# A change to a kernel

A Trainium2 kernel in raw Bass. Each change is traced through the code before it is run; then its result is given, and at the end why.

## The inputs

From the reference program:

~~~python
kernel_name = 'mk_macaron_d1_jaxref_r8_a5b7fc'
~~~

The reference program's inputs, by name, type and shape:

~~~text
L0_attn_x: float32 [1, 1024, 256]
L0_attn_Wq: float32 [256, 256]
L0_attn_Wk: float32 [256, 256]
L0_attn_Wv: float32 [256, 256]
L0_attn_Wo: float32 [256, 256]
L0_attn_norm_w: float32 [256]
L0_ffn_gate_w: float32 [16, 256]
L0_ffn_sgate_w: float32 [1, 256]
L0_ffn_w13: float32 [16, 352, 256]
L0_ffn_w2: float32 [16, 256, 176]
L0_ffn_shared_gate_up_w: float32 [1408, 256]
L0_ffn_shared_down_w: float32 [256, 704]
~~~

## The kernel

This version passes the check below. Parts that the changes do not touch are left out, as marked.

~~~python
from contextlib import ExitStack
import numpy as np
import concourse.bass as bass
from concourse import mybir
F32 = mybir.dt.float32
I32 = mybir.dt.int32
ALU = mybir.AluOpType
ACT = mybir.ActivationFunctionType
AX = mybir.AxisListType
P = 128
N = 1024
D = 256
KD = D // P
NT = N // P
HALF = 512
NE, TOPK = 16, 4
FE, FS = 176, 704
KE = FE // 2
KR = 96
NC = NE + 1
CH = 64
NH = 2
LN_EPS, RMS_EPS = 1e-5, 1e-6
TL = (TOPK * N + NE * (P - 1)) // P
SLOTS = TL * P
R_CF, R_ID, ROW = D, D + NE, D + NE + 4
NA = 2
NX, NY = 3, 4
NJ = 6
LAST = FS - (NJ - 1) * P
UNITS = 2 * NJ
FRONT = UNITS - 2
SHARED = NT + NT // 2
C_ID, C_TRI, C_LE, C_SE, C_ST, C_SLOT, C_TILE = 0, 128, 384, 512, 640, 768, 768 + TL
C_ALL = C_TILE + TL
I_TOK, I_DUMP = 0, NT
I_ALL = NT + TL
def spread(a, axis, n):
    a = a.unsqueeze(axis)
    shape = list(a.shape)
    shape[axis] = n
    return a.broadcast_to(shape)
def macaron(nc, x, w13, w2, wsh1, wsh2, wgate, wkqv, woT, normw, consts, iconsts, out):
    ctx = ExitStack()
    def sb(name, shape, dt=F32):
        return ctx.enter_context(nc.sbuf_tensor(name, shape, dt))
    def sem(name):
        return ctx.enter_context(nc.semaphore(name))
    with ctx:
        ps = ctx.enter_context(nc.psum_tensor("ps", [P, 8, HALF], F32))
        slots_dram = nc.dram_tensor("slots", [SLOTS, ROW], F32, kind="Internal").ap()
        sums_dram = [[nc.dram_tensor(f"sums{f}_{a}", [N + P, D], F32, kind="Internal").ap() for a in range(NA)]
                     for f in range(2)]
        cst = sb("cst", [P, C_ALL])
        ics = sb("ics", [P, I_ALL], I32)
        X = sb("X", [P, NT, D])
        XR = sb("XR", [P, NT, ROW])
        XT = sb("XT", [P, KD, N])
        W13 = sb("W13", [P, NE, KD, 2 * FE])
        W2 = sb("W2", [KR, NE, 2, D])
        WS1 = sb("WS1", [P, KD, 2 * NJ - 1, P])
        WS2 = sb("WS2", [P, NJ, D])
        WG = sb("WG", [P, KD, NC])
        WA = sb("WA", [P, KD, 3 * D])
        WO = sb("WO", [P, NH, D])
        nw = sb("nw", [P, NH])
        eps_ln = sb("eps_ln", [P, 1])
        eps_rms = sb("eps_rms", [P, 1])
        one = sb("one", [P, 1])
        ones = sb("ones", [P, P])
        zeros = sb("zeros", [P, ROW])
# ... lines 72 to 94 left out
        cmp = sb("cmp", [P, TL, NE])
        v1 = sb("v1", [P, TL])
        v2 = sb("v2", [P, TL])
        valid = sb("valid", [P, TL], I32)
        tab = sb("tab", [P, TL], I32)
        idx = sb("idx", [P, TL], I32)
        ar = sb("ar", [P, 6 * N])
        def area(at, n):
            return ar[:, at:at + n]
        Sg = [area(h * HALF, HALF) for h in range(2)]
        Hs = [area((2 + h) * HALF, HALF) for h in range(2)]
        xt = [area(2048 + h * D, D) for h in range(2)]
        sg = [area(2560 + h * FE, FE) for h in range(2)]
        hm = [area(2560 + (2 + h) * FE, FE) for h in range(2)]
        ht = [ar[0:KE, 3264 + h * D:3264 + (h + 1) * D] for h in range(2)]
        xs_all = sb("xs", [P, NX * ROW])
        xs = [xs_all[:, i * ROW:(i + 1) * ROW] for i in range(NX)]
        ys = [area(3776 + i * D, D) for i in range(NY)]
        back = sb("back", [P, NT, D])
        acb = [back[:, i * 2 * NA:(i + 1) * 2 * NA, :].rearrange("p (a t) n -> p a t n", a=NA) for i in range(2)]
        A = area(0, 2 * N).rearrange("p (h n) -> p h n", h=NH)
        K = area(2 * N, 2 * N).rearrange("p (h n) -> p h n", h=NH)
        Q = area(4 * N, 2 * N).rearrange("p (h n) -> p h n", h=NH)
        E1 = sb("E1", [P, NH, N])
        V = back
        steps = sb("steps", [P, D])
        Kg = [sb(f"Kg{p}", [P, NH, P]) for p in range(2)]
        Qd = [sb(f"Qd{p}", [P, NH, P]) for p in range(4)]
        Kt = [sb(f"Kt{p}", [P, D]) for p in range(2)]
        U = [xs_all[:, i * D:(i + 1) * D].rearrange("p (h n) -> p h n", h=NH) for i in range(2)]
        ST = [sb(f"ST{i}", [P, NH, P]) for i in range(3)]
        lf = sb("lf", [P, NH, NT])
        ls = sb("ls", [P, NH, NT])
        lm = sb("lm", [P, NH, NT])
        G = sb("G", [P, NH, NT])
        SM = [sb(f"SM{p}", [P, NH * P]) for p in range(3)]
        OT = [sb(f"OT{p}", [P, NH, P]) for p in range(4)]
        Os = [cmp[:, p * 16:(p + 1) * 16, :].rearrange("p t e -> p (t e)").rearrange("p (h n) -> p h n", h=NH) for p in range(2)]
        rl = sb("rl", [P, NT])
        rr = sb("rr", [P, NT])
        ident = cst[:, C_ID:C_ID + P]
        tri2 = cst[:, C_TRI:C_TRI + NH * P].bitcast(I32)
        minus_later = cst[:, C_LE:C_LE + P]
        scan_e = cst[:, C_SE:C_SE + P]
        scan_t = cst[:, C_ST:C_ST + P]
        slot_no = cst[:, C_SLOT:C_SLOT + TL]
        tile_no = cst[:, C_TILE:C_TILE + TL]
        token_no = ics[:, I_TOK:I_TOK + NT]
        dump_no = ics[:, I_DUMP:I_DUMP + TL]
        s_x = [sem(f"s_x{q}") for q in range(4)]
        s_cst, s_ics, s_wg, s_ws, s_ws2, s_we, s_wa, s_fill, s_zero, s_zero2, s_out = (
            sem(n) for n in "s_cst s_ics s_wg s_ws s_ws2 s_we s_wa s_fill s_zero s_zero2 s_out".split())
        s_set, s_ids = sem("s_set"), sem("s_ids")
        s_mv, s_ln, s_rs, s_xn, s_tp, s_xc = (sem(n) for n in "s_mv s_ln s_rs s_xn s_tp s_xc".split())
        s_lg, s_lgc, s_ex, s_sgx, s_sel, s_rank, s_pos, s_disp, s_tab, s_chain = (
            sem(n) for n in "s_lg s_lgc s_ex s_sgx s_sel s_rank s_pos s_disp s_tab s_chain".split())
        s_ug, s_uu, s_usi, s_uh, s_u2, s_xsh = (sem(n) for n in "s_ug s_uu s_usi s_uh s_u2 s_xsh".split())
        s_xs = [sem(f"s_xs{i}") for i in range(NX)]
        s_tx, s_xtc, s_l1, s_sil, s_hm, s_ht, s_htc, s_l2, s_y = (
            sem(n) for n in "s_tx s_xtc s_l1 s_sil s_hm s_ht s_htc s_l2 s_y".split())
        s_sum = [sem(f"s_sum{a}") for a in range(NA)]
        s_acb = [sem(f"s_acb{i}") for i in range(2)]
        s_tmp, s_xu = sem("s_tmp"), sem("s_xu")
        a_kp, a_qp, a_sk, a_s2, a_sq, a_q, a_wo = (sem("a_" + n) for n in "kp qp sk s2 sq q wo".split())
        a_steps, a_L, a_K, a_A, a_e = (sem("a_" + n) for n in "steps L K A e".split())
# ... lines 160 to 162 left out
        block = ctx.enter_context(nc.Block())
        def wait(eng, s, v):
            if v > 0:
                eng.wait_ge(s, v)
        def half(h):
            return slice(h * HALF, (h + 1) * HALF)
        def tok(t):
            return slice(t * P, (t + 1) * P)
        def quarter(q):
            return slice(q * D, (q + 1) * D)
        def t_bank(c, t):
            return (t % 2, 6 + t % 2, 3)[c]
        B_KT, B_SC, B_KV, B_Y = 4, 5, 6, 7
        def rates_to(c, t):
            return NT // 2 * c + (t // 2 + 1 if c < 2 else t + 1)
        def ups(f, u):
            return (NJ - 1) * (2 * f + u // NJ) + min(u % NJ + 1, NJ - 1)
        def shared_to(f, t):
            return SHARED * f + (t if t < NT // 2 else t + NT // 2) + 1
        def turns_of(a):
            return len(range(a, TL, NA))
        @block.sync
        def _(sp):
            def load_x(q):
                sp.dma_start(X[:, 2 * q:2 * q + 2, :], x[:, 2 * q:2 * q + 2, :]).then_inc(s_x[q], 16)
            load_x(0)
            load_x(1)
            sp.dma_start(cst[:, :], consts).then_inc(s_cst, 16)
            sp.dma_start(WG[:, :, :], wgate).then_inc(s_wg, 16)
            load_x(2)
            load_x(3)
            sp.dma_start(ics[:, :], iconsts).then_inc(s_ics, 16)
            sp.dma_start(WS1[:, :, 0:4, :], wsh1[:, :, 0:4, :]).then_inc(s_ws, 16)
            sp.dma_start(WS2[:, 0:2, :], wsh2[:, 0:2, :]).then_inc(s_ws, 16)
            sp.wait_ge(s_set, 1)
            sp.dma_start(slots_dram.rearrange("(t p) n -> p t n", p=P), spread(zeros[:, :], 1, TL)).then_inc(s_fill, 16)
            sp.dma_start(WS1[:, :, 4:, :], wsh1[:, :, 4:, :]).then_inc(s_ws2, 16)
            sp.dma_start(WS2[:, 2:, :], wsh2[:, 2:, :]).then_inc(s_ws2, 16)
            for e in range(0, NE, 4):
                sp.dma_start(W13[:, e:e + 4, :, :], w13[e:e + 4].rearrange("e k p n -> p e k n")).then_inc(s_we, 16)
            sp.dma_start(W2[:, :, :, :], w2.rearrange("e c p n -> p e c n")).then_inc(s_we, 16)
            for a in range(NA):
                sp.dma_start(sums_dram[0][a][:, :].rearrange("(t p) n -> p t n", p=P),
                             spread(zeros[:, 0:D], 1, NT + 1)).then_inc(s_zero, 16)
            def meanwhile(i):
                if i < KD:
                    sp.dma_start(WA[:, i, :], wkqv[:, i, :]).then_inc(s_wa, 16)
                elif i == KD:
                    sp.dma_start(WO[:, :, :], woT).then_inc(s_wa, 16)
                elif i == KD + 1:
                    sp.dma_start(nw[:, :], normw).then_inc(s_wa, 16)
                elif i < KD + 2 + NA * (NT + 1):
                    a, t = divmod(i - KD - 2, NT + 1)
                    sp.dma_start(sums_dram[1][a][tok(t), :], zeros[:, 0:D]).then_inc(s_zero2, 16)
            for f in range(2):
                sp.wait_ge(s_disp, 16 * NT * TOPK * (f + 1))
                for i in range(TL):
                    wait(sp, s_hm, TL * f + i - NX + 1)
                    sp.dma_start(xs[i % NX], slots_dram[tok(i), :]).then_inc(s_xs[i % NX], 16)
                    if f == 0 and i >= NX:
                        meanwhile(i - NX)
                for a in range(NA):
                    sp.wait_ge(s_sum[a], 16 * turns_of(a) * (f + 1))
                for q in range(NT // 2):
                    wait(sp, s_xu, NT * 2 * f + 2 * q - 2 if q >= 2 else 0)
                    for a in range(NA):
                        rows = sums_dram[f][a][2 * q * P:(2 * q + 2) * P, :].rearrange("(t p) n -> p t n", p=P)
                        sp.dma_start(acb[q % 2][:, a, :, :], rows).then_inc(s_acb[q % 2], 16)
            for t in range(NT):
                sp.wait_ge(s_xu, 2 * NT + t + 1)
                sp.dma_start(out[tok(t), :], X[:, t, :]).then_inc(s_out, 16)
            sp.wait_ge(s_out, 16 * NT)
        @block.tensor
        def _(pe):
            def keep_warm(n, bank):
                for _ in range(n):
                    pe.matmul(ps[:, bank, :], warm[:, 0:P], warm[:, :], start=True, stop=True)
            def turned(c, t):
                pe.wait_ge(s_xn, NT * c + t + 1)
                wait(pe, s_xc, NT * c + t - (1 if c < 2 else 0))
                for k in range(KD):
                    mm = pe.transpose(ps[:, t_bank(c, t), k * P:(k + 1) * P], XR[:, t, k * P:(k + 1) * P], ident)
                mm.then_inc(s_tp, 1)
            def logits(f, t):
                pe.wait_ge(s_xc, NT * 2 * f + t + 1)
                for k in range(KD):
                    mm = pe.matmul(ps[:, 2, t * NC:(t + 1) * NC], XT[:, k, tok(t)], WG[:, k, :], start=k == 0, stop=k == KD - 1)
                if t == NT - 1:
                    mm.then_inc(s_lg, 1)
            def ranks(f):
                pe.wait_ge(s_sel, f + 1)
                pe.matmul(ps[:, 3, 0:NT * NE], ones[:, :], upto[:, :, :].rearrange("p e t -> p t e"), start=True, stop=False)
                pe.matmul(ps[:, 3, 0:NT * NE], minus_later, gt[:, :, :].rearrange("p t e -> p (t e)"), start=False, stop=True)
                pe.matmul(ps[:, 3, NT * NE:NT * NE + NE], ones[:, :], upto[:, :, NT - 1], start=True, stop=True).then_inc(s_rank, 1)
            def unit_in(f, u):
                h, j = u // NJ, u % NJ
                if u == 0:
                    pe.wait_ge(s_ws, 32)
                if u == 2:
                    pe.wait_ge(s_ws2, 32)
                wait(pe, s_uh, UNITS * f + u - 1)
                last = j == NJ - 1
                for k in range(KD):
# ... lines 266 to 273 left out
            def unit_out(f, u):
                h, j = u // NJ, u % NJ
                if u == 0:
                    pe.wait_ge(s_xc, NT * (2 * f + 1))
                if u == NJ:
                    pe.wait_ge(s_pos, f + 1)
                if u == FRONT:
                    pe.wait_ge(s_y, TL * (f + 1))
                first, done = j == 0 or u == FRONT, j == NJ - 1 or u == FRONT - 1
                pe.wait_ge(s_uh, UNITS * f + u + 1)
                rows = slice(0, LAST if j == NJ - 1 else P)
                for i in range(4):
                    mm = pe.matmul(ps[:, 2 * h + i // 2, i % 2 * D:(i % 2 + 1) * D], Hs[u % 2][rows, tok(i)], WS2[rows, j, :],
                                   start=first and i % 2 == 0, stop=done, skip_group_check=True)
                mm.then_inc(s_u2, 1)
            def slot_turn(f, i):
                pe.wait_ge(s_xs[i % NX], 16 * (len(range(i % NX, TL, NX)) * f + i // NX + 1))
                if i < 2:
                    pe.wait_ge(s_xsh, SHARED * f + NT // 2)
                wait(pe, s_xtc, TL * f + i - 1)
                for k in range(KD):
                    mm = pe.transpose(ps[:, i % 2, k * P:(k + 1) * P], xs[i % NX][:, k * P:(k + 1) * P], ident)
                mm.then_inc(s_tx, 1)
            def slot_in(f, i, e):
                if i == 0:
                    pe.wait_ge(s_we, 80)
                pe.wait_ge(s_xtc, TL * f + i + 1)
                if i < 2:
                    pe.wait_ge(s_uh, UNITS * f + FRONT)
                else:
                    pe.wait_ge(s_hm, TL * f + i - 1)
                for k in range(KD):
                    w = W13[:, bass.ds(e, 1), k, :].rearrange("p a n -> p (a n)")
                    mm = pe.matmul(ps[:, 4 + i % 2, 0:2 * FE], xt[i % 2][:, k * P:(k + 1) * P], w, start=k == 0, stop=k == KD - 1)
                mm.then_inc(s_l1, 1)
            def slot_hidden(f, i):
                pe.wait_ge(s_hm, TL * f + i + 1)
                wait(pe, s_htc, TL * f + i - 1)
                for c in range(2):
                    mm = pe.transpose(ps[0:KE, 6 + i % 2, c * P:(c + 1) * P], hm[i % 2][:, c * KE:(c + 1) * KE], ident)
                mm.then_inc(s_ht, 1)
            def slot_out(f, i, e):
                if i < 2:
                    pe.wait_ge(s_xsh, SHARED * f + NT)
                wait(pe, s_y, TL * f + i - 1)
                pe.wait_ge(s_htc, TL * f + i + 1)
                for c in range(2):
                    w = W2[0:KE, bass.ds(e, 1), c, :].rearrange("p a n -> p (a n)")
                    mm = pe.matmul(ps[:, 2 + i % 2, 0:D], ht[i % 2][:, c * P:(c + 1) * P], w, start=c == 0, stop=c == 1)
                mm.then_inc(s_l2, 1)
            def expert(i):
                return nc.values_load(tab[0:1, i:i + 1], engines=[mybir.EngineType.PE], min_val=0, max_val=NE - 1,
                                      skip_runtime_bounds_check_because="a count of tiles, held at the last expert's number")
            def ffn(f):
                if f == 0:
                    pe.wait_ge(s_cst, 16)
                    pe.wait_ge(s_wg, 16)
                    for t in range(NT + 1):
                        if t < NT:
                            turned(0, t)
                        if t > 0:
                            logits(0, t - 1)
                unit_in(f, 0)
                ranks(f)
                unit_in(f, 1)
                unit_out(f, 0)
                for u in range(2, FRONT):
                    unit_in(f, u)
                    unit_out(f, u - 1)
                unit_out(f, FRONT - 1)
                if f == 1:
                    keep_warm(8, 6)
                pe.wait_ge(s_tab, f + 1)
                slot_turn(f, 0)
                e = [None] * TL
                e[0] = expert(0)
                for i in range(TL + 2):
                    if i < TL:
                        slot_in(f, i, e[i])
                    if i + 1 < TL:
                        slot_turn(f, i + 1)
                    if i >= 2:
                        slot_out(f, i - 2, e[i - 2])
                    if i + 1 < TL:
                        e[i + 1] = expert(i + 1)
                    if 1 <= i <= TL:
                        slot_hidden(f, i - 1)
                unit_in(f, FRONT)
                for u in range(FRONT + 1, UNITS):
                    unit_in(f, u)
                    unit_out(f, u - 1)
                unit_out(f, UNITS - 1)
            def attention():
                pe.wait_ge(s_wa, 64)
                def project(h, e, cols, bank, done):
                    for k in range(KD):
                        mm = pe.matmul(ps[:, bank + 2 * h + e, :], WA[:, k, cols + e * P:cols + (e + 1) * P], XT[:, k, half(h)],
                                       start=k == 0, stop=k == KD - 1)
                    mm.then_inc(done, 1)
                def keys_in(h):
                    pe.wait_ge(s_xc, NT + 4 * h + 4)
                    for e in range(NH):
                        project(h, e, 0, 0, a_kp)
                def query_in(h, e):
                    project(h, e, D, 4, a_qp)
# ... lines 379 to 400 left out
                def turn_k(t):
                    pe.wait_ge(a_kg, t + 1)
                    wait(pe, a_kt, t)
                    for h in range(NH):
                        mm = pe.transpose(ps[:, B_KT, h * P:(h + 1) * P], Kg[t % 2][:, h, :], ident)
                    mm.then_inc(a_c, 1)
                def scores(t):
                    pe.wait_ge(a_qk, t + 1)
                    wait(pe, a_sm, t)
                    for h in range(NH):
                        mm = pe.matmul(ps[:, B_SC, h * P:(h + 1) * P], Kg[t % 2][:, h, :], Qd[t % 4][:, h, :], start=True, stop=True)
                    mm.then_inc(a_sc, 1)
# ... lines 413 to 469 left out
        def _(act):
            chain = [0]
            def rates(c, t, n):
                some = slice(t, t + n)
                act.wait_ge(s_mv, NT * c + t + n)
                act.activation(lnv[:, some], mv[:, some, 1], ACT.Ln, bias=eps_ln[:, :]).then_inc(s_ln, 1)
                act.wait_ge(s_ln, rates_to(c, t))
                act.activation(rstd[:, some], lnv[:, some], ACT.Exp, scale=-0.5).then_inc(s_rs, 1)
            def copied(c, t):
                act.wait_ge(s_tp, NT * c + t + 1)
                src = ps[:, t_bank(c, t), 0:D].rearrange("p (k n) -> p k n", k=KD)
                act.activation(XT[:, :, tok(t)], src, ACT.Copy).then_inc(s_xc, 1)
            def norm(c):
                rates(c, 0, 2)
                for q in range(1, 4):
                    copied(c, 2 * q - 2)
                    copied(c, 2 * q - 1)
                    rates(c, 2 * q, 2)
                if c > 0:
                    act.preload_act_table(ACT.Sigmoid)
                for t in range(NT - 2, NT):
                    copied(c, t)
            def router(f):
                act.wait_ge(s_lgc, f + 1)
                act.activation(ex[:, :, :], lg[:, :, :], ACT.Exp).then_inc(s_ex, 1)
                sgate = ps[:, 2, 0:NT * NC].rearrange("p (t c) -> p t c", c=NC)[:, :, NE]
                act.activation(sgt[:, :], sgate, ACT.Exp, scale=-1.0).then_inc(s_sgx, 1)
            def unit(f, u):
                act.wait_ge(s_ug, UNITS * f + u + 1)
                wait(act, s_uh, UNITS * f + u - 1)
                rows = slice(0, LAST if u % NJ == NJ - 1 else P)
                act.activation(Sg[u % 2][rows, :], ps[rows, 4 + u % 2, :], ACT.Silu).then_inc(s_usi, 1)
            def slots(f):
                def turned(i):
                    act.wait_ge(s_tx, TL * f + i + 1)
                    wait(act, s_l1, TL * f + i - 1)
                    act.activation(xt[i % 2], ps[:, i % 2, 0:D], ACT.Copy).then_inc(s_xtc, 1)
                def silu(i):
                    act.wait_ge(s_l1, TL * f + i + 1)
                    wait(act, s_hm, TL * f + i - 1)
                    act.activation(sg[i % 2], ps[:, 4 + i % 2, 0:FE], ACT.Silu).then_inc(s_sil, 1)
                turned(0)
                for i in range(TL):
                    silu(i)
                    if i + 1 < TL:
                        turned(i + 1)
            def ffn(f):
                if f == 0:
                    norm(0)
                router(f)
                for u in range(FRONT):
                    unit(f, u)
                slots(f)
                for u in range(FRONT, UNITS):
                    unit(f, u)
            def attention():
                norm(1)
                for h in range(2):
                    for e in range(NH):
                        act.wait_ge(a_kp, 2 * h + e + 1)
                        act.activation(A[:, e, half(h)], ps[:, 2 * h + e, :], ACT.Sigmoid).then_inc(a_sk, 1)
                    for e in range(NH):
                        act.wait_ge(a_sk, 2 * h + e + 1)
                        act.activation(E1[:, e, half(h)], A[:, e, half(h)], ACT.Sigmoid).then_inc(a_s2, 1)
                    for e in range(NH):
                        act.wait_ge(a_qp, 2 * h + e + 1)
                        act.activation(Q[:, e, half(h)], ps[:, 4 + 2 * h + e, :], ACT.Sigmoid).then_inc(a_sq, 1)
                act.preload_act_table_set("natural_log_exp_and_others")
                def logs(q):
                    act.wait_ge(a_s2, 4 if q > 1 else 2)
                    act.activation(A[:, :, quarter(q)], E1[:, :, quarter(q)], ACT.Ln).then_inc(a_L, 1)
                def decays(q):
                    act.wait_ge(a_A, q + 1)
# ... lines 543 to 547 left out
                def keys(t):
                    act.wait_ge(a_c, t + 1)
                    wait(act, a_kv, t - 1)
                    act.activation(Kt[t % 2][:, :], ps[:, B_KT, 0:D], ACT.Copy).then_inc(a_kt, 1)
                def state(t):
                    act.wait_ge(a_u, t)
                    wait(act, a_o, t - 2)
                    for h in range(NH):
                        ins = act.activation(ST[t % 3][:, h, :], U[(t - 1) % 2][:, h, :], ACT.Copy, scale=G[:, h, t:t + 1])
                    ins.then_inc(a_st, 1)
                def outputs(t):
                    act.wait_ge(a_o, t + 1)
                    wait(act, f_y, t - 3)
                    out_t = ps[:, t % 2, 0:NH * P].rearrange("p (h n) -> p h n", h=NH)
                    act.activation(OT[t % 4][:, :, :], out_t, ACT.Copy).then_inc(a_ow, 1)
                def rms(t):
                    act.wait_ge(f_y, t + 1)
                    act.activation(rl[:, t:t + 1], ps[:, B_Y, D:D + 1], ACT.Ln, bias=eps_rms[:, :], scale=1.0 / D).then_inc(f_ln, 1)
                    act.wait_ge(f_ln, t + 1)
                    act.activation(rr[:, t:t + 1], rl[:, t:t + 1], ACT.Exp, scale=-0.5).then_inc(f_r, 1)
# ... lines 568 to 600 left out
        def _(pool):
            def dispatch(f):
                pool.wait_ge(s_ids, 1)
                pool.wait_ge(s_fill, 16)
                pool.wait_ge(s_pos, f + 1)
                for t in range(NT):
                    for r in range(TOPK):
# ... lines 608 to 610 left out
                    if f == 1 and t in (2, 5):
                        pool.wait_ge(s_disp, 16 * TOPK * (NT * f + t + 1))
            def gather_sums(f):
                pool.wait_ge((s_zero, s_zero2)[f], 16 * NA * (1, NT + 1)[f])
                for i in range(TL):
                    a = i % NA
                    pool.wait_ge(s_y, TL * f + i + 1)
                    wait(pool, s_sum[a], 16 * (turns_of(a) * f + i // NA))
                    pool.indirect_dma_start(
                        out=sums_dram[f][a][:, :], out_offset=bass.IndirectOffsetOnAxis(ap=idx[:, i:i + 1], axis=0),
                        in_=ys[i % NY], in_offset=None, compute_op=ALU.add).then_inc(s_sum[a], 16)
            pool.memset(steps[:, :], 1.0).then_inc(a_steps, 1)
            pool.wait_ge(a_steps, 1)
            pool.memset(steps[:, :].rearrange("p (c n) -> p c n", n=CH)[:, :, 0], 0.0).then_inc(a_steps, 1)
            def attention():
                def grown(t):
                    pool.wait_ge(a_e, t // 2 + 1)
                    pool.wait_ge(a_K, t // 4 + 1)
                    wait(pool, a_sc, t - 1)
                    pool.tensor_tensor(Kg[t % 2][:, :, :], K[:, :, tok(t)], A[:, :, tok(t)], ALU.mult).then_inc(a_kg, 1)
                def decayed(t):
                    pool.wait_ge(a_q, 2 * (t // 4) + 2)
                    wait(pool, a_o, t - 3)
                    pool.tensor_tensor(Qd[t % 4][:, :, :], Q[:, :, tok(t)], E1[:, :, tok(t)], ALU.mult).then_inc(a_qk, 1)
                def squares(t):
                    pool.wait_ge(a_ow, t + 1)
                    wait(pool, f_y, t - 1)
                    pool.tensor_tensor(Os[t % 2], OT[t % 4][:, :, :], OT[t % 4][:, :, :], ALU.mult).then_inc(f_sq, 1)
                for i in range(NT + 3):
                    if i < NT:
                        grown(i)
                        decayed(i)
                    if i >= 3:
                        squares(i - 3)
# ... lines 645 to 650 left out
        def _(dve):
            chain = [0]
            def link(ins):
                chain[0] += 1
                ins.then_inc(s_chain, 1)
                dve.wait_ge(s_chain, chain[0])
            def experts(a):
                return spread(a, 2, NE)
            def stats(c, t):
                if c == 0:
                    dve.wait_ge(s_x[t // 2], 16)
                else:
                    dve.wait_ge(s_xu, NT * (c - 1) + t + 1)
                link(dve.bn_stats(st6[:, t, :], X[:, t, :]))
                dve.bn_aggr(mv[:, t, :], st6[:, t, :]).then_inc(s_mv, 1)
            def scale(c, t):
                dve.wait_ge(s_rs, rates_to(c, t))
                dve.wait_ge(s_mv, NT * c + t + 1)
                dve.tensor_scalar(XR[:, t, 0:D], X[:, t, :], mv[:, t, 0:1], rstd[:, t:t + 1], ALU.subtract, ALU.mult).then_inc(s_xn, 1)
            def norm(c, added):
                for t in range(NT):
                    added(t)
                    stats(c, t)
                    if t >= 2 and t % 2 == 0:
                        scale(c, t - 2)
                        scale(c, t - 1)
                scale(c, NT - 2)
                scale(c, NT - 1)
            def unit(f, u):
                dve.wait_ge(s_usi, UNITS * f + u + 1)
                if u % NJ < NJ - 1:
                    dve.wait_ge(s_uu, ups(f, u))
                wait(dve, s_u2, UNITS * f + u - 1)
                if u % NJ < NJ - 1:
                    ins = dve.tensor_tensor(Hs[u % 2], ps[:, 6 + u % 2, :], Sg[u % 2], ALU.mult)
                else:
                    ins = dve.tensor_tensor(Hs[u % 2][0:LAST, :], ps[LAST:P, 4 + u % 2, :], Sg[u % 2][0:LAST, :], ALU.mult)
                ins.then_inc(s_uh, 1)
            def shared_sums(f, h, units):
                dve.wait_ge(s_u2, UNITS * f + units)
                for i in range(4):
                    t = 4 * h + i
                    dve.scalar_tensor_tensor(X[:, t, :], ps[:, 2 * h + i // 2, i % 2 * D:(i % 2 + 1) * D], gate[:, t:t + 1],
                                             X[:, t, :], ALU.mult, ALU.add).then_inc(s_xsh, 1)
            def choose(f):
                dve.wait_ge(s_lg, f + 1)
                logit = ps[:, 2, 0:NT * NC].rearrange("p (t c) -> p t c", c=NC)[:, :, 0:NE]
                link(dve.tensor_reduce(t1[:, :], logit, AX.X, ALU.max))
                dve.tensor_tensor(lg[:, :, :], logit, experts(t1[:, :]), ALU.subtract).then_inc(s_lgc, 1)
                dve.wait_ge(s_ex, f + 1)
                link(dve.tensor_reduce(t1[:, :], ex[:, :, :], AX.X, ALU.add))
# ... lines 702 to 740 left out
            def tables(f):
                def ge(to, number, limit):
                    link(dve.tensor_tensor(cmp[:, :, :], spread(number, 2, NE), spread(limit, 1, TL), ALU.is_ge))
                    link(dve.tensor_reduce(to, cmp[:, :, :], AX.X, ALU.add))
                if f > 0:
                    dve.wait_ge(s_sum[(TL - 1) % NA], 16 * turns_of((TL - 1) % NA) * f)
                dve.tensor_copy(idx[:, :], dump_no)
                ge(v1[:, :], tile_no, cum[:, :])
                link(dve.tensor_scalar(tab[:, :], v1[:, :], float(NE - 1), None, ALU.min))
                ge(v1[:, :], slot_no, low[:, :])
                ge(v2[:, :], slot_no, high[:, :])
                dve.tensor_tensor(valid[:, :], v1[:, :], v2[:, :], ALU.subtract).then_inc(s_tab, 1)
            def slots(f):
                def expert(i):
                    return nc.values_load(tab[0:1, i:i + 1], engines=[mybir.EngineType.DVE], min_val=0, max_val=NE - 1,
                                          skip_runtime_bounds_check_because="a count of tiles, held at the last expert's number")
                def hidden(i, e):
                    dve.wait_ge(s_xs[i % NX], 16 * (len(range(i % NX, TL, NX)) * f + i // NX + 1))
                    row = xs[i % NX]
                    dve.copy_predicated(idx[:, i:i + 1], valid[:, i:i + 1], row[:, R_ID:R_ID + 1].bitcast(I32))
                    dve.wait_ge(s_sil, TL * f + i + 1)
                    wait(dve, s_ht, TL * f + i - 1)
                    dve.scalar_tensor_tensor(hm[i % 2], ps[:, 4 + i % 2, FE:2 * FE], row[:, bass.ds(e + R_CF, 1)], sg[i % 2],
                                             ALU.mult, ALU.mult).then_inc(s_hm, 1)
                def turned(i):
                    dve.wait_ge(s_ht, TL * f + i + 1)
                    wait(dve, s_l2, TL * f + i - 1)
                    dve.tensor_copy(ht[i % 2], ps[0:KE, 6 + i % 2, 0:D]).then_inc(s_htc, 1)
                def result(i):
                    dve.wait_ge(s_l2, TL * f + i + 1)
                    if i >= NY:
                        a = (i - NY) % NA
                        dve.wait_ge(s_sum[a], 16 * (turns_of(a) * f + (i - NY) // NA + 1))
                    dve.tensor_copy(ys[i % NY], ps[:, 2 + i % 2, 0:D]).then_inc(s_y, 1)
                dve.wait_ge(s_tab, f + 1)
                e = expert(0)
                for i in range(TL + 2):
                    if i < TL:
                        hidden(i, e)
                    if i + 1 < TL:
                        e = expert(i + 1)
                    if i >= 2:
                        result(i - 2)
                    if 1 <= i <= TL:
                        turned(i - 1)
            def combine(f, t):
                q = t // 2
                if t == NT // 2:
                    shared_sums(f, 1, UNITS)
                dve.wait_ge(s_acb[q % 2], 16 * NA * (NT // 4 * f + q // 2 + 1))
                dve.wait_ge(s_xsh, shared_to(f, t))
                dve.tensor_tensor(X[:, t, :], X[:, t, :], acb[q % 2][:, 0, t % 2, :], ALU.add).then_inc(s_tmp, 1)
                dve.wait_ge(s_tmp, NT * f + t + 1)
                dve.tensor_tensor(X[:, t, :], X[:, t, :], acb[q % 2][:, 1, t % 2, :], ALU.add).then_inc(s_xu, 1)
            def ffn(f):
                choose(f)
                places(f)
                unit(f, 0)
                unit(f, 1)
                tables(f)
                for u in range(2, NJ + 1):
                    unit(f, u)
                shared_sums(f, 0, NJ)
                for u in range(NJ + 1, FRONT):
                    unit(f, u)
                shared_sums(f, 1, FRONT)
                slots(f)
                for u in range(FRONT, UNITS):
                    unit(f, u)
            def attention():
                for h in range(2):
                    dve.wait_ge(a_s2, 2 * h + 2)
                    dve.tensor_scalar(K[:, :, half(h)], E1[:, :, half(h)], -1.0, 1.0, ALU.mult, ALU.add).then_inc(a_K, 1)
                    for e in range(NH):
                        dve.wait_ge(a_sq, 2 * h + e + 1)
                        dve.tensor_tensor(Q[:, e, half(h)], ps[:, 4 + 2 * h + e, :], Q[:, e, half(h)], ALU.mult).then_inc(a_q, 1)
                for k in range(NH):
                    ins = dve.tensor_scalar(WO[:, k, :], WO[:, k, :], nw[:, k:k + 1], None, ALU.mult)
                ins.then_inc(a_wo, 1)
                dve.wait_ge(a_steps, 2)
                def sums(q):
                    dve.wait_ge(a_L, q + 1)
                    for h in range(NH):
                        a = A[:, h, quarter(q)]
                        ins = dve.tensor_tensor_scan(a, steps[:, :], a, 0.0, ALU.mult, ALU.add)
                    link(ins)
                    a = A[:, :, quarter(q)].rearrange("p h (t n) -> p h t n", n=P)
                    two = slice(2 * q, 2 * q + 2)
                    dve.tensor_copy(ls[:, :, two], a[:, :, :, P - 1])
                    link(dve.tensor_copy(lf[:, :, two], a[:, :, :, CH - 1]))
                    dve.tensor_tensor(a[:, :, :, 0:CH], a[:, :, :, 0:CH], spread(lf[:, :, two], 3, CH), ALU.subtract)
                    some = slice(max(2 * q, 1), 2 * q + 2)
                    past = slice(max(2 * q, 1) - 1, 2 * q + 1)
                    dve.tensor_tensor(lm[:, :, some], ls[:, :, past], lf[:, :, some], ALU.add).then_inc(a_A, 1)
                def values(b):
                    dve.wait_ge(a_vp, b + 1)
                    dve.tensor_copy(V[:, 2 * b:2 * b + 2, :], ps[:, b, :].rearrange("p (t n) -> p t n", n=D)).then_inc(a_v, 1)
                def masked(t):
                    dve.wait_ge(a_sc, t + 1)
                    wait(dve, a_o, t - 2)
                    dve.copy_predicated(SM[t % 3][:, :], tri2, ps[:, B_SC, 0:NH * P]).then_inc(a_sm, 1)
                def summed(t):
                    dve.wait_ge(a_kv, t + 1)
                    wait(dve, a_st, t - 1)
                    kv = ps[:, B_KV, 0:NH * P].rearrange("p (h n) -> p h n", h=NH)
                    if t == 0:
# ... lines 847 to 853 left out
                def added(t):
                    dve.wait_ge(f_r, t + 1)
                    dve.scalar_tensor_tensor(X[:, t, :], ps[:, B_Y, 0:D], rr[:, t:t + 1], X[:, t, :],
                                             ALU.mult, ALU.add).then_inc(s_xu, 1)
                for q in range(2):
                    sums(q)
# ... lines 860 to 874 left out
            dve.memset(zeros[:, :], 0.0)
            dve.memset(warm[:, :], 0.0)
            dve.memset(ones[:, :], 1.0)
            dve.memset(eps_ln[:, :], LN_EPS)
            dve.memset(eps_rms[:, :], RMS_EPS)
            dve.memset(one[:, :], 1.0).then_inc(s_set, 1)
            for a in range(3):
                dve.memset(SM[a][:, :], 0.0)
            dve.memset(XR[:, :, R_ID:ROW], 0.0)
            norm(0, lambda t: None)
            dve.wait_ge(s_ics, 16)
            dve.tensor_copy(XR[:, :, R_ID:R_ID + 1].bitcast(I32), token_no.unsqueeze(2)).then_inc(s_ids, 1)
            dve.wait_ge(s_cst, 16)
            ffn(0)
            norm(1, lambda t: combine(0, t))
# ... lines 890 to 895 left out
    def tiles(w):
        return np.ascontiguousarray(w.reshape(-1, P, w.shape[1]).transpose(1, 0, 2))
    w13, w2 = a["L0_ffn_w13"], a["L0_ffn_w2"]
# ... lines 899 to 923 left out
        "wkqv": tiles(np.concatenate([a["L0_attn_Wk"], a["L0_attn_Wq"], a["L0_attn_Wv"]]).T),
        "woT": tiles(a["L0_attn_Wo"].T),
# ... lines 926 to 929 left out
def kernel(**inputs):
# ... lines 931 to 934 left out
    args = [nc.dram_tensor(k, v.shape, mybir.dt.from_np(v.dtype), kind="ExternalInput").ap() for k, v in arrays.items()]
    out = nc.dram_tensor("out_t", (N, D), F32, kind="ExternalOutput").ap()
# ... lines 937 to 940 left out
~~~

## The check

Each version is built for the chip and then run in the instruction-level simulator with its race detector on. The run must end, and the outputs must be finite and agree with the reference within bounds. A version can fail by a data race, a semaphore race, a deadlock, NaN or inf, wrong values, a read of memory that it has not written, or a refusal by the build. The simulator fills memory that was never written with NaN and refuses most reads of bytes that still belong to an earlier tile.

## Change 1, to the kernel above

~~~diff
--- before.py
+++ after.py
@@ -1,8 +1,10 @@
+import math
 from contextlib import ExitStack
 import numpy as np
 import concourse.bass as bass
 from concourse import mybir
 F32 = mybir.dt.float32
+F32R = mybir.dt.float32r
 I32 = mybir.dt.int32
 ALU = mybir.AluOpType
 ACT = mybir.ActivationFunctionType
@@ -16,6 +18,7 @@
 NE, TOPK = 16, 4
 FE, FS = 176, 704
 KE = FE // 2
+PARTED = {3: (0, 2), 4: (2, 5), 5: (5, 8), 6: (8, 11), 7: (11, 14), 8: (14, NE)}
 KR = 96
 NC = NE + 1
 CH = 64
@@ -56,13 +59,27 @@
         X = sb("X", [P, NT, D])
         XR = sb("XR", [P, NT, ROW])
         XT = sb("XT", [P, KD, N])
-        W13 = sb("W13", [P, NE, KD, 2 * FE])
+        WH = sb("WH", [P, NE, KD, 2 * FE], F32R)
+        with nc.sbuf_tensor("WL", [P, NE, KD, 2 * FE], F32R) as WL:
+            pass
+        WR_all = sb("WR", [P, NE * KD * 2 * FE])
+        WR = WR_all.rearrange("p (e k n) -> p e k n", e=NE, k=KD)
+        taken = [0]
+        def aside(*shape):
+            n = math.prod(shape)
+            at = taken[0]
+            taken[0] += n
+            assert taken[0] <= NE * KD * 2 * FE
+            a = WR_all[:, at:at + n]
+            if len(shape) > 1:
+                a = a.rearrange("p (a n) -> p a n", a=shape[0])
+            return a
         W2 = sb("W2", [KR, NE, 2, D])
         WS1 = sb("WS1", [P, KD, 2 * NJ - 1, P])
         WS2 = sb("WS2", [P, NJ, D])
         WG = sb("WG", [P, KD, NC])
-        WA = sb("WA", [P, KD, 3 * D])
-        WO = sb("WO", [P, NH, D])
+        WA = aside(KD, 3 * D)
+        WO = aside(NH, D)
         nw = sb("nw", [P, NH])
         eps_ln = sb("eps_ln", [P, 1])
         eps_rms = sb("eps_rms", [P, 1])
@@ -98,37 +115,41 @@
         valid = sb("valid", [P, TL], I32)
         tab = sb("tab", [P, TL], I32)
         idx = sb("idx", [P, TL], I32)
+        with nc.sbuf_tensor("xt", [P, 2, D], F32R) as xt_all:
+            with nc.sbuf_tensor("xl", [P, 2, D], F32R) as xl_all:
+                pass
+        xt = [xt_all[:, h, :] for h in range(2)]
+        xl = [xl_all[:, h, :] for h in range(2)]
         ar = sb("ar", [P, 6 * N])
         def area(at, n):
             return ar[:, at:at + n]
-        Sg = [area(h * HALF, HALF) for h in range(2)]
-        Hs = [area((2 + h) * HALF, HALF) for h in range(2)]
-        xt = [area(2048 + h * D, D) for h in range(2)]
-        sg = [area(2560 + h * FE, FE) for h in range(2)]
-        hm = [area(2560 + (2 + h) * FE, FE) for h in range(2)]
-        ht = [ar[0:KE, 3264 + h * D:3264 + (h + 1) * D] for h in range(2)]
+        Sg = [area(1024 + h * HALF, HALF) for h in range(2)]
+        Hs = [area(1024 + (2 + h) * HALF, HALF) for h in range(2)]
+        sg = [area(3072 + h * FE, FE) for h in range(2)]
+        hm = [area(3072 + (2 + h) * FE, FE) for h in range(2)]
+        ht = [ar[0:KE, 4480 + h * D:4480 + (h + 1) * D] for h in range(2)]
         xs_all = sb("xs", [P, NX * ROW])
         xs = [xs_all[:, i * ROW:(i + 1) * ROW] for i in range(NX)]
-        ys = [area(3776 + i * D, D) for i in range(NY)]
-        back = sb("back", [P, NT, D])
+        ys = [area(4992 + i * D, D) for i in range(NY)]
+        back = aside(NT, D)
         acb = [back[:, i * 2 * NA:(i + 1) * 2 * NA, :].rearrange("p (a t) n -> p a t n", a=NA) for i in range(2)]
         A = area(0, 2 * N).rearrange("p (h n) -> p h n", h=NH)
         K = area(2 * N, 2 * N).rearrange("p (h n) -> p h n", h=NH)
         Q = area(4 * N, 2 * N).rearrange("p (h n) -> p h n", h=NH)
-        E1 = sb("E1", [P, NH, N])
+        E1 = aside(NH, N)
         V = back
-        steps = sb("steps", [P, D])
-        Kg = [sb(f"Kg{p}", [P, NH, P]) for p in range(2)]
-        Qd = [sb(f"Qd{p}", [P, NH, P]) for p in range(4)]
-        Kt = [sb(f"Kt{p}", [P, D]) for p in range(2)]
+        steps = aside(D)
+        Kg = [aside(NH, P) for _ in range(2)]
+        Qd = [aside(NH, P) for _ in range(4)]
+        Kt = [aside(D) for _ in range(2)]
         U = [xs_all[:, i * D:(i + 1) * D].rearrange("p (h n) -> p h n", h=NH) for i in range(2)]
-        ST = [sb(f"ST{i}", [P, NH, P]) for i in range(3)]
+        ST = [aside(NH, P) for _ in range(3)]
         lf = sb("lf", [P, NH, NT])
         ls = sb("ls", [P, NH, NT])
         lm = sb("lm", [P, NH, NT])
         G = sb("G", [P, NH, NT])
-        SM = [sb(f"SM{p}", [P, NH * P]) for p in range(3)]
-        OT = [sb(f"OT{p}", [P, NH, P]) for p in range(4)]
+        SM = [aside(NH * P) for _ in range(3)]
+        OT = [aside(NH, P) for _ in range(4)]
         Os = [cmp[:, p * 16:(p + 1) * 16, :].rearrange("p t e -> p (t e)").rearrange("p (h n) -> p h n", h=NH) for p in range(2)]
         rl = sb("rl", [P, NT])
         rr = sb("rr", [P, NT])
@@ -142,8 +163,10 @@
         token_no = ics[:, I_TOK:I_TOK + NT]
         dump_no = ics[:, I_DUMP:I_DUMP + TL]
         s_x = [sem(f"s_x{q}") for q in range(4)]
-        s_cst, s_ics, s_wg, s_ws, s_ws2, s_we, s_wa, s_fill, s_zero, s_zero2, s_out = (
-            sem(n) for n in "s_cst s_ics s_wg s_ws s_ws2 s_we s_wa s_fill s_zero s_zero2 s_out".split())
+        s_cst, s_ics, s_wg, s_ws, s_ws2, s_w2, s_wa, s_fill, s_zero, s_zero2, s_out = (
+            sem(n) for n in "s_cst s_ics s_wg s_ws s_ws2 s_w2 s_wa s_fill s_zero s_zero2 s_out".split())
+        s_we = [sem(f"s_we{q}") for q in range(NE // 4)]
+        s_wh, s_wl, s_xl = (sem(n) for n in "s_wh s_wl s_xl".split())
         s_set, s_ids = sem("s_set"), sem("s_ids")
         s_mv, s_ln, s_rs, s_xn, s_tp, s_xc = (sem(n) for n in "s_mv s_ln s_rs s_xn s_tp s_xc".split())
         s_lg, s_lgc, s_ex, s_sgx, s_sel, s_rank, s_pos, s_disp, s_tab, s_chain = (
@@ -199,28 +222,31 @@
             sp.dma_start(WS1[:, :, 4:, :], wsh1[:, :, 4:, :]).then_inc(s_ws2, 16)
             sp.dma_start(WS2[:, 2:, :], wsh2[:, 2:, :]).then_inc(s_ws2, 16)
             for e in range(0, NE, 4):
-                sp.dma_start(W13[:, e:e + 4, :, :], w13[e:e + 4].rearrange("e k p n -> p e k n")).then_inc(s_we, 16)
-            sp.dma_start(W2[:, :, :, :], w2.rearrange("e c p n -> p e c n")).then_inc(s_we, 16)
+                sp.dma_start(WR[:, e:e + 4, :, :], w13[e:e + 4].rearrange("e k p n -> p e k n")).then_inc(s_we[e // 4], 16)
+            sp.dma_start(W2[:, :, :, :], w2.rearrange("e c p n -> p e c n")).then_inc(s_w2, 16)
             for a in range(NA):
                 sp.dma_start(sums_dram[0][a][:, :].rearrange("(t p) n -> p t n", p=P),
                              spread(zeros[:, 0:D], 1, NT + 1)).then_inc(s_zero, 16)
             def meanwhile(i):
-                if i < KD:
-                    sp.dma_start(WA[:, i, :], wkqv[:, i, :]).then_inc(s_wa, 16)
-                elif i == KD:
-                    sp.dma_start(WO[:, :, :], woT).then_inc(s_wa, 16)
-                elif i == KD + 1:
-                    sp.dma_start(nw[:, :], normw).then_inc(s_wa, 16)
-                elif i < KD + 2 + NA * (NT + 1):
-                    a, t = divmod(i - KD - 2, NT + 1)
+                if i < NA * (NT + 1):
+                    a, t = divmod(i, NT + 1)
                     sp.dma_start(sums_dram[1][a][tok(t), :], zeros[:, 0:D]).then_inc(s_zero2, 16)
             for f in range(2):
+                if f == 1:
+                    sp.wait_ge(s_xu, 2 * NT)
+                    for e in range(0, NE, 4):
+                        sp.dma_start(WR[:, e:e + 4, :, :], w13[e:e + 4].rearrange("e k p n -> p e k n")).then_inc(s_we[e // 4], 16)
                 sp.wait_ge(s_disp, 16 * NT * TOPK * (f + 1))
                 for i in range(TL):
                     wait(sp, s_hm, TL * f + i - NX + 1)
                     sp.dma_start(xs[i % NX], slots_dram[tok(i), :]).then_inc(s_xs[i % NX], 16)
                     if f == 0 and i >= NX:
                         meanwhile(i - NX)
+                if f == 0:
+                    sp.wait_ge(s_l1, TL)
+                    sp.dma_start(WA[:, :, :], wkqv).then_inc(s_wa, 16)
+                    sp.dma_start(WO[:, :, :], woT).then_inc(s_wa, 16)
+                    sp.dma_start(nw[:, :], normw).then_inc(s_wa, 16)
                 for a in range(NA):
                     sp.wait_ge(s_sum[a], 16 * turns_of(a) * (f + 1))
                 for q in range(NT // 2):
@@ -291,20 +317,27 @@
                 if i < 2:
                     pe.wait_ge(s_xsh, SHARED * f + NT // 2)
                 wait(pe, s_xtc, TL * f + i - 1)
+                wait(pe, s_xl, TL * f + i - 1)
                 for k in range(KD):
                     mm = pe.transpose(ps[:, i % 2, k * P:(k + 1) * P], xs[i % NX][:, k * P:(k + 1) * P], ident)
                 mm.then_inc(s_tx, 1)
             def slot_in(f, i, e):
                 if i == 0:
-                    pe.wait_ge(s_we, 80)
+                    pe.wait_ge(s_wl, NE * (f + 1))
                 pe.wait_ge(s_xtc, TL * f + i + 1)
                 if i < 2:
                     pe.wait_ge(s_uh, UNITS * f + FRONT)
                 else:
                     pe.wait_ge(s_hm, TL * f + i - 1)
+                to = ps[:, 4 + i % 2, 0:2 * FE]
                 for k in range(KD):
-                    w = W13[:, bass.ds(e, 1), k, :].rearrange("p a n -> p (a n)")
-                    mm = pe.matmul(ps[:, 4 + i % 2, 0:2 * FE], xt[i % 2][:, k * P:(k + 1) * P], w, start=k == 0, stop=k == KD - 1)
+                    token = xt[i % 2][:, k * P:(k + 1) * P]
+                    pe.matmul(to, token, WH[:, bass.ds(e, 1), k, :].rearrange("p a n -> p (a n)"), start=k == 0, stop=False)
+                    pe.matmul(to, token, WL[:, bass.ds(e, 1), k, :].rearrange("p a n -> p (a n)"), start=False, stop=False)
+                pe.wait_ge(s_xl, TL * f + i + 1)
+                for k in range(KD):
+                    mm = pe.matmul(to, xl[i % 2][:, k * P:(k + 1) * P], WH[:, bass.ds(e, 1), k, :].rearrange("p a n -> p (a n)"),
+                                   start=False, stop=k == KD - 1)
                 mm.then_inc(s_l1, 1)
             def slot_hidden(f, i):
                 pe.wait_ge(s_hm, TL * f + i + 1)
@@ -313,6 +346,8 @@
                     mm = pe.transpose(ps[0:KE, 6 + i % 2, c * P:(c + 1) * P], hm[i % 2][:, c * KE:(c + 1) * KE], ident)
                 mm.then_inc(s_ht, 1)
             def slot_out(f, i, e):
+                if i == 0:
+                    pe.wait_ge(s_w2, 16)
                 if i < 2:
                     pe.wait_ge(s_xsh, SHARED * f + NT)
                 wait(pe, s_y, TL * f + i - 1)
@@ -364,7 +399,7 @@
                     unit_out(f, u - 1)
                 unit_out(f, UNITS - 1)
             def attention():
-                pe.wait_ge(s_wa, 64)
+                pe.wait_ge(s_wa, 48)
                 def project(h, e, cols, bank, done):
                     for k in range(KD):
                         mm = pe.matmul(ps[:, bank + 2 * h + e, :], WA[:, k, cols + e * P:cols + (e + 1) * P], XT[:, k, half(h)],
@@ -508,17 +543,33 @@
                     act.wait_ge(s_l1, TL * f + i + 1)
                     wait(act, s_hm, TL * f + i - 1)
                     act.activation(sg[i % 2], ps[:, 4 + i % 2, 0:FE], ACT.Silu).then_inc(s_sil, 1)
+                def result(i):
+                    act.wait_ge(s_l2, TL * f + i + 1)
+                    if i >= NY:
+                        a = (i - NY) % NA
+                        act.wait_ge(s_sum[a], 16 * (turns_of(a) * f + (i - NY) // NA + 1))
+                    act.activation(ys[i % NY], ps[:, 2 + i % 2, 0:D], ACT.Copy).then_inc(s_y, 1)
                 turned(0)
-                for i in range(TL):
-                    silu(i)
+                for i in range(TL + 2):
+                    if i < TL:
+                        silu(i)
                     if i + 1 < TL:
                         turned(i + 1)
+                    if i >= 2:
+                        result(i - 2)
+            def part(u):
+                for e in range(*PARTED.get(u, (0, 0))):
+                    if e % 4 == 0:
+                        act.wait_ge(s_we[e // 4], 16)
+                    act.activation(WH[:, e, :, :], WR[:, e, :, :], ACT.Copy).then_inc(s_wh, 1)
             def ffn(f):
                 if f == 0:
                     norm(0)
                 router(f)
                 for u in range(FRONT):
                     unit(f, u)
+                    if f == 0:
+                        part(u)
                 slots(f)
                 for u in range(FRONT, UNITS):
                     unit(f, u)
@@ -619,10 +670,13 @@
                     pool.indirect_dma_start(
                         out=sums_dram[f][a][:, :], out_offset=bass.IndirectOffsetOnAxis(ap=idx[:, i:i + 1], axis=0),
                         in_=ys[i % NY], in_offset=None, compute_op=ALU.add).then_inc(s_sum[a], 16)
-            pool.memset(steps[:, :], 1.0).then_inc(a_steps, 1)
-            pool.wait_ge(a_steps, 1)
-            pool.memset(steps[:, :].rearrange("p (c n) -> p c n", n=CH)[:, :, 0], 0.0).then_inc(a_steps, 1)
             def attention():
+                pool.wait_ge(s_l1, TL)
+                for a in range(3):
+                    pool.memset(SM[a][:, :], 0.0).then_inc(a_steps, 1)
+                pool.memset(steps[:, :], 1.0).then_inc(a_steps, 1)
+                pool.wait_ge(a_steps, 4)
+                pool.memset(steps[:, :].rearrange("p (c n) -> p c n", n=CH)[:, :, 0], 0.0).then_inc(a_steps, 1)
                 def grown(t):
                     pool.wait_ge(a_e, t // 2 + 1)
                     pool.wait_ge(a_K, t // 4 + 1)
@@ -686,6 +740,13 @@
                 else:
                     ins = dve.tensor_tensor(Hs[u % 2][0:LAST, :], ps[LAST:P, 4 + u % 2, :], Sg[u % 2][0:LAST, :], ALU.mult)
                 ins.then_inc(s_uh, 1)
+            def part(f, u):
+                for e in range(*PARTED.get(u, (0, 0))):
+                    if f == 0:
+                        dve.wait_ge(s_wh, e + 1)
+                    elif e % 4 == 0:
+                        dve.wait_ge(s_we[e // 4], 32)
+                    dve.tensor_tensor(WL[:, e, :, :], WR[:, e, :, :], WH[:, e, :, :].bitcast(F32), ALU.subtract).then_inc(s_wl, 1)
             def shared_sums(f, h, units):
                 dve.wait_ge(s_u2, UNITS * f + units)
                 for i in range(4):
@@ -766,21 +827,19 @@
                     dve.wait_ge(s_ht, TL * f + i + 1)
                     wait(dve, s_l2, TL * f + i - 1)
                     dve.tensor_copy(ht[i % 2], ps[0:KE, 6 + i % 2, 0:D]).then_inc(s_htc, 1)
-                def result(i):
-                    dve.wait_ge(s_l2, TL * f + i + 1)
-                    if i >= NY:
-                        a = (i - NY) % NA
-                        dve.wait_ge(s_sum[a], 16 * (turns_of(a) * f + (i - NY) // NA + 1))
-                    dve.tensor_copy(ys[i % NY], ps[:, 2 + i % 2, 0:D]).then_inc(s_y, 1)
+                def left(i):
+                    dve.wait_ge(s_xtc, TL * f + i + 1)
+                    wait(dve, s_l1, TL * f + i - 1)
+                    dve.tensor_tensor(xl[i % 2], ps[:, i % 2, 0:D], xt[i % 2].bitcast(F32), ALU.subtract).then_inc(s_xl, 1)
                 dve.wait_ge(s_tab, f + 1)
+                left(0)
                 e = expert(0)
-                for i in range(TL + 2):
+                for i in range(TL + 1):
                     if i < TL:
                         hidden(i, e)
                     if i + 1 < TL:
                         e = expert(i + 1)
-                    if i >= 2:
-                        result(i - 2)
+                        left(i + 1)
                     if 1 <= i <= TL:
                         turned(i - 1)
             def combine(f, t):
@@ -800,9 +859,11 @@
                 tables(f)
                 for u in range(2, NJ + 1):
                     unit(f, u)
+                    part(f, u)
                 shared_sums(f, 0, NJ)
                 for u in range(NJ + 1, FRONT):
                     unit(f, u)
+                    part(f, u)
                 shared_sums(f, 1, FRONT)
                 slots(f)
                 for u in range(FRONT, UNITS):
@@ -817,7 +878,7 @@
                 for k in range(NH):
                     ins = dve.tensor_scalar(WO[:, k, :], WO[:, k, :], nw[:, k:k + 1], None, ALU.mult)
                 ins.then_inc(a_wo, 1)
-                dve.wait_ge(a_steps, 2)
+                dve.wait_ge(a_steps, 5)
                 def sums(q):
                     dve.wait_ge(a_L, q + 1)
                     for h in range(NH):
@@ -878,8 +939,6 @@
             dve.memset(eps_ln[:, :], LN_EPS)
             dve.memset(eps_rms[:, :], RMS_EPS)
             dve.memset(one[:, :], 1.0).then_inc(s_set, 1)
-            for a in range(3):
-                dve.memset(SM[a][:, :], 0.0)
             dve.memset(XR[:, :, R_ID:ROW], 0.0)
             norm(0, lambda t: None)
             dve.wait_ge(s_ics, 16)
~~~

### Trace

**Step 1. Hunks in order.**
- `F32R`, `math` and `PARTED` (experts 0..15 over units 3..8) are added.
- `W13` becomes `WH` (F32R). `WL` is opened and closed at once, then `WR_all` follows at the same size. `aside` carves WA, WO, back, E1, steps, Kg, Qd, Kt, ST, SM and OT from WR.
- `xt` and `xl` are opened and closed before `ar`. Sg, Hs, sg, hm, ht and ys move inside `ar`.
- `s_we` becomes four semaphores; `s_w2`, `s_wh`, `s_wl` and `s_xl` are new.
- Sync: WR loads, a reload for f=1, and WA/WO/nw after `s_l1`.
- PE: three-product matmuls, new waits, `s_wa` 48.
- ACT: `result` and `part`. Pool: memsets of SM and steps inside attention. DVE: `part`, `left`, no `result`, `a_steps` 5.

**Step 2. Do the closed tensors overlay as intended?** The allocation is scoped, so closing WL frees its 16·2·352·4 = 45056 bytes and WR takes the same bytes. xt takes 2048 bytes and xl the next 2048. After both close, `ar` begins at xt's start, so xt is floats 0..511 and xl is 512..1023. Sg starts at 1024 and ends at 2048, Hs 2048..3071, sg 3072..3423, hm 3424..3775, ht 4480..4991, ys 4992..6015, below 6144. No FFN buffers overlap.

**Step 3. Space.** The aside floats: WA 1536, WO 512, back 2048, E1 2048, steps 256, Kg 512, Qd 1024, Kt 512, ST 768, SM 768, OT 1024, in total 11008, under 11264. SBUF growth is 45056 − 44032 = 1024 bytes. The full total needs left-out lines 72 to 94 and cannot be formed. The printed large buffers come to about 200 KiB of the 208 KiB usable, so some risk remains.

**Step 4. First-pass weight split.** ACT `part(3)` waits `s_we[0]` 16 and copies WR into WH for e=0,1. e=4 falls in u=5's range (5,8)? No: u=4 has (2,5), which contains e=4. e=8 is in u=6 and e=12 in u=7. Each quarter is thus waited for before its first read. DVE waits `s_wh` ≥ e+1, then writes WL[e] over WR[e], reading and writing the same element addresses. ACT has completed its read by then. DVE calls cover units 2..6 and 7..9, so all keys 3..8. `s_wl` reaches 16, which PE awaits at f=0. ACT runs unit(u) before part(u), so there is no cycle with DVE's unit(u).

**Step 5. Second pass.** `s_xu` is 8 after combine(0) and 16 after attention's `added(7)`; sync waits for 2·NT = 16. Could some attention user of WR bytes still be running? added(7) waits `f_r`, which follows `f_y`, the PE product that reads WO and OT. By name `f_sq` marks Pool's squares, but the PE wait on it is in left-out lines. Earlier reads on PE finish in order. The reload then raises each `s_we` to 32; DVE waits 32 at e=0,4,8,12, and WH still holds pass-one values. `s_wl` reaches 32, as PE requires. Sync issues this before waiting `s_disp`, with no dependence back on dispatch.

**Step 6. When do aside buffers overwrite WL?** WA, WO and nw load after `s_l1` ≥ 47, when TL = 6128//128 = 47 and the last reader of WL has finished. Three DMAs give 48, matching PE. acb loads follow both full `s_sum` counts, in either f, and each sum follows `s_y`, `s_l2` and therefore `s_l1`. Pool's memsets wait `s_l1` 47, give a_steps 4, and the fifth zeroes the steps columns; DVE waits 5. SM is thus written before the masked copies. E1 is written only after `a_sk`, later than PE's slots.

**Step 7. Slot loop, PSUM and xt/xl.** Trip 0: PE transposes slot 0 into bank 0; ACT writes xt[0], `s_xtc`=1; DVE `left(0)` waits 1 and only then reads bank 0. The engines therefore do not collide there. The Trainium skill permits one PSUM tensor input to a VectorE instruction, and `left` has one. slot_turn(2) waits `s_xtc` 1 and `s_xl` 1, freeing bank 0. ACT turned(2) waits `s_l1` 1, and slot_in(0) finished after waiting `s_xl` 1, so DVE had read xt[0]. left(2) waits the same `s_l1`, protecting xl[0]. The pattern holds at slot 20 and at 46.

**Step 8. Can the new order lock?** Take i=20. PE slot_in(20) needs xl of 20, produced in DVE trip 19 after hidden(19), which needs slot_in(19). PE slot_turn(21) needs xtc and xl ≥ 20. ACT turned(21) follows silu(20), whose `s_l1` came from slot_in(20). DVE turned(19) needs PE slot_hidden(19) in PE trip 20, before which slot_out(18) needs htc 19 from DVE trip 19 and `s_y` ≥ 17, from ACT result(16) in trip 18. result(18) in ACT trip 20 needs slot_out(18). Every dependency points backward. Last trips: DVE ends at i=47 with turned(46); ACT runs to 48 with result(46). No wait lacks its increment.

**Step 9. Moved `result`.** Banks 2 and 3 are read by ACT only; slot_out waits `s_y` two slots back, and unit_out(10) waits `s_y` 47(f+1). Pool's gather also reads idx, written by DVE `copy_predicated`. Is that still ordered? It precedes `s_hm` on DVE's in-order queue, and `s_hm` leads through PE, `s_htc`, `s_l2` to ACT's `s_y`. It is. ys reuse keeps its `s_sum` wait. For tables(1), combine's `s_acb` waits already cover both sums.

**Step 10. Accumulation and values.** In bank 4+i%2 only the k=0 WH product has start; the other five add, and stop falls on the last. Sum = xt·WH + xt·WL + xl·WH; only the tiny xl·WL term is missing. F32R operands pair on both sides, are produced by F32R-typed writes, and are bitcast for the subtraction. N=352 fits one bank.

**Step 11. Attention over `ar`.** A now covers xt, xl and Sg; K covers Hs, sg and hm; Q covers ht and ys. Their writes follow norm(1), whose combine waits for shared sums and gathers. In f=1 the xt, xl and Sg writes follow `s_xu` 16 through the norm steps for c=2. `s_zero2` still receives 18 DMAs, since 44 calls of meanwhile are available.

**Step 12. Weighing.** No fault was met. Riskiest is the WR reload over attention's buffers, closed by `sp.wait_ge(s_xu, 2 * NT)`, with the squares link resting on left-out lines. Builder treatment of F32R and space remain small doubts. The forecast is that the version passes.

Verdict before the run: it passes the check (chance of passing: 80 in 100).

### Result

The version passed the check. It also gave the right result on a Trainium2 chip.

## Why change 1 passed

A near version failed with a semaphore race:

~~~text
SemaphoreRace: Activation (I-6081) waits for semaphore $109 s_we >= 16, which can be met by SP (I-65) (incremented it to 16) and also by SP (I-69) (incremented it to 80): on hardware the wait may pass after either.
~~~

From that version to this one:

~~~diff
--- before.py
+++ after.py
@@ -164,6 +164,7 @@
         dump_no = ics[:, I_DUMP:I_DUMP + TL]
         s_x = [sem(f"s_x{q}") for q in range(4)]
-        s_cst, s_ics, s_wg, s_ws, s_ws2, s_we, s_we2, s_wa, s_fill, s_zero, s_zero2, s_out = (
-            sem(n) for n in "s_cst s_ics s_wg s_ws s_ws2 s_we s_we2 s_wa s_fill s_zero s_zero2 s_out".split())
+        s_cst, s_ics, s_wg, s_ws, s_ws2, s_w2, s_wa, s_fill, s_zero, s_zero2, s_out = (
+            sem(n) for n in "s_cst s_ics s_wg s_ws s_ws2 s_w2 s_wa s_fill s_zero s_zero2 s_out".split())
+        s_we = [sem(f"s_we{q}") for q in range(NE // 4)]
         s_wh, s_wl, s_xl = (sem(n) for n in "s_wh s_wl s_xl".split())
         s_set, s_ids = sem("s_set"), sem("s_ids")
@@ -222,6 +223,6 @@
             sp.dma_start(WS2[:, 2:, :], wsh2[:, 2:, :]).then_inc(s_ws2, 16)
             for e in range(0, NE, 4):
-                sp.dma_start(WR[:, e:e + 4, :, :], w13[e:e + 4].rearrange("e k p n -> p e k n")).then_inc(s_we, 16)
-            sp.dma_start(W2[:, :, :, :], w2.rearrange("e c p n -> p e c n")).then_inc(s_we, 16)
+                sp.dma_start(WR[:, e:e + 4, :, :], w13[e:e + 4].rearrange("e k p n -> p e k n")).then_inc(s_we[e // 4], 16)
+            sp.dma_start(W2[:, :, :, :], w2.rearrange("e c p n -> p e c n")).then_inc(s_w2, 16)
             for a in range(NA):
                 sp.dma_start(sums_dram[0][a][:, :].rearrange("(t p) n -> p t n", p=P),
@@ -235,5 +236,5 @@
                     sp.wait_ge(s_xu, 2 * NT)
                     for e in range(0, NE, 4):
-                        sp.dma_start(WR[:, e:e + 4, :, :], w13[e:e + 4].rearrange("e k p n -> p e k n")).then_inc(s_we2, 16)
+                        sp.dma_start(WR[:, e:e + 4, :, :], w13[e:e + 4].rearrange("e k p n -> p e k n")).then_inc(s_we[e // 4], 16)
                 sp.wait_ge(s_disp, 16 * NT * TOPK * (f + 1))
                 for i in range(TL):
@@ -347,5 +348,5 @@
             def slot_out(f, i, e):
                 if i == 0:
-                    pe.wait_ge(s_we, 80)
+                    pe.wait_ge(s_w2, 16)
                 if i < 2:
                     pe.wait_ge(s_xsh, SHARED * f + NT)
@@ -560,5 +561,5 @@
                 for e in range(*PARTED.get(u, (0, 0))):
                     if e % 4 == 0:
-                        act.wait_ge(s_we, 16 * (e // 4 + 1))
+                        act.wait_ge(s_we[e // 4], 16)
                     act.activation(WH[:, e, :, :], WR[:, e, :, :], ACT.Copy).then_inc(s_wh, 1)
             def ffn(f):
@@ -745,5 +746,5 @@
                         dve.wait_ge(s_wh, e + 1)
                     elif e % 4 == 0:
-                        dve.wait_ge(s_we2, 16 * (e // 4 + 1))
+                        dve.wait_ge(s_we[e // 4], 32)
                     dve.tensor_tensor(WL[:, e, :, :], WR[:, e, :, :], WH[:, e, :, :].bitcast(F32), ALU.subtract).then_inc(s_wl, 1)
             def shared_sums(f, h, units):
~~~

The easiest place to break is the load of `WR` in four quarters, each consumed as it arrives. In the near version the four loads and the `W2` load all incremented `s_we`, up to 80, and Activation waited for 16 before reading the first quarter. The message says that this wait can be met by SP (I-65) or by SP (I-69). It names no quarter; by count, the increment to 80 is likely the `W2` load. The rule comes from the message, and a skill page supports it: DMAs in flight on one semaphore can fill each other's count.

The passing version has `s_we = [sem(f"s_we{q}") for q in range(NE // 4)]` and a separate `s_w2`, so `act.wait_ge(s_we[e // 4], 16)` can be met only by its own quarter. The reload does reuse the four semaphores, taking each to 32, but sync first passes `sp.wait_ge(s_xu, 2 * NT)`, long after Activation's first-pass waits. `DVE` waits for 32, which needs both loads of that quarter. The near version's `s_we2` waits, `16 * (e // 4 + 1)`, had the same shape; the message names only `s_we`.

The same `s_xu` wait holds the reload behind the attention buffers in `WR`.

The trace in hindsight. Steps 4 to 6 decided it: quarter waits, the reload gate, the buffers reusing `WR`. Step 4 says "Each quarter is thus waited for", but neither it nor step 5 tests whether another DMA could meet that 16, which is what broke the near version.

Step 9 is false in "Banks 2 and 3 are read by ACT only": `shared_sums(f, 1, ...)` on DVE reads them too, kept apart by slot_out's wait for `SHARED * f + NT` on `s_xsh` and by `s_u2`. These numbers recount correctly: 47 tiles, 11008 of 11264 floats, 18 zeroing DMAs in 44 calls.

Step 5's squares link and step 11's norm steps for c=2 rest on left-out lines. The pass settles the doubts on space and on F32R at build; the chip run agrees on values.

To carry over. When a change starts consuming a DMA load piece by piece, check that no other DMA in flight together with a piece's load increments the semaphore that piece waits on, unless the wait counts them all. Where a semaphore is reused for a second load, find the wait that holds that load behind the first load's waiters or behind the first load's own increments.
